# A change to a kernel

A Trainium2 kernel in raw Bass. Each change is traced through the code before it is run; then its result is given, and at the end why.

## The inputs

The reference program's inputs, by name, type and shape:

~~~text
x: float32 [50000, 64]
src: int32 [25000]
dst: int32 [25000]
edge_attr_64: float32 [25000, 64]
L0_gnn_eps: float32 [1]
L0_gnn_W1: float32 [64, 128]
L0_gnn_b1: float32 [128]
L0_gnn_gamma1: float32 [128]
L0_gnn_beta1: float32 [128]
L0_gnn_W2: float32 [128, 64]
L0_gnn_b2: float32 [64]
L0_gnn_gamma2: float32 [64]
L0_gnn_beta2: float32 [64]
L1_gnn_lin1_w: float32 [3, 64, 64]
L1_gnn_lin2_w: float32 [3, 64, 64]
L1_gnn_root_w: float32 [3, 64, 64]
L1_gnn_root_b: float32 [3, 64]
L1_gnn_final_w: float32 [64, 256]
L1_gnn_final_b: float32 [64]
~~~

## The kernel

This version passes the check below. Parts that the changes do not touch are left out, as marked.

~~~python
from contextlib import ExitStack
import concourse.bass as bass
from concourse import mybir
F32 = mybir.dt.float32
F16 = mybir.dt.float16
I32 = mybir.dt.int32
ALU = mybir.AluOpType
ACT = mybir.ActivationFunctionType
AX_X = mybir.AxisListType.X
P = 128
D = 64
N = 50000
E = 25000
C = 196
J = 8
H = J // 2
G = 49
T = G * J
B = C // G
NP = T * P
LAST = (N - (G - 1) * P * J) // J
PAD = NP - 1
LAYERS = 3
# ... lines 24 to 31 stand in the diff
class Chain:
    def __init__(self, eng, sem):
        self.eng, self.sem, self.n = eng, sem, 0
    def add(self, ins):
        self.n += 1
        ins.then_inc(self.sem, 1)
        return self.n
    def link(self, ins):
        self.add(ins)
        self.eng.wait_ge(self.sem, self.n)
class Scope:
    count = 0
    def __init__(self, nc, name):
        Scope.count += 1
        self.nc, self.name, self.ctx = nc, f"{name}{Scope.count}", ExitStack()
        self.sems = []
    def __enter__(self):
        self.ctx.__enter__()
        return self
    def __exit__(self, *a):
        if self.sems:
            self.nc.clear_and_free_semaphores(self.sems)
            self.nc.all_engine_barrier()
        return self.ctx.__exit__(*a)
    def sb(self, name, shape, dt=F32):
        return self.ctx.enter_context(self.nc.sbuf_tensor(f"{self.name}_{name}", shape, dt))
    def ps(self, name, shape, dt=F32):
        return self.ctx.enter_context(self.nc.psum_tensor(f"{self.name}_ps_{name}", shape, dt))
    def sem(self, name):
        self.sems.append(self.nc.alloc_semaphore(name=f"{self.name}_sem_{name}"))
        return self.sems[-1]
def by_group(eng, body, late=0):
    for g in range(8):
        body(g, g % 4)
    with eng.Fori(2, G // 4) as i:
        for s in range(4):
            body(4 * i + s, s)
    for g in range(G - 1, G + late):
        body(g, g % 4)
def past(g, n):
    return not isinstance(g, int) or g >= n
def back(stage, eng, g, s, lag):
    if not isinstance(g, int) or 0 <= g - lag < G:
        stage(eng, g - lag, (s - lag) % 4)
def uses(g, s):
    return (g - s % 2) * 8 + 16
def rows(table, g):
    v = table.rearrange("(g p f) d -> g p (f d)", p=P, f=J)
    return v[bass.ds(g, 1), :, :].rearrange("a p f -> (a p) f")
def outer_rows(nc, x, g):
    if isinstance(g, int) and g == G - 1:
        return x[(G - 1) * P * J:N, :].rearrange("(p f) d -> p (f d)", f=J)
    return rows(x[0:(G - 1) * P * J, :], g)
def lanes(g):
    return LAST if isinstance(g, int) and g == G - 1 else P
class Sorting:
    def __init__(self, nc, s):
        self.key = s.sb("key", [P, 2, C], I32)
        self.tile = s.sb("tile", [P, 2, C])
        self.lane = s.sb("lane", [P, 2, C])
        self.base = s.sb("base", [P, 2, T])
        self.total = s.sb("total", [P, 2, T])
        self.front = s.sb("front", [P, T])
        self.rank = s.sb("rank", [P, C])
        self.spot = s.sb("spot", [P, C], I32)
        self.pay = s.sb("pay", [P, C, 4])
        self.tables = [nc.dram_tensor(f"sorted{d}", (P * C, w), F32, kind="Internal").ap() for d, w in enumerate((W_ROW, 4))]
        self.iota = s.sb("iota", [P, T])
        self.iota16 = s.sb("iota16", [P, T], F16)
        self.offs = s.sb("offs", [1, 1, T], I32)
        self.below = s.sb("below", [P, P], F16)
        self.upto = s.sb("upto", [P, P], F16)
        self.ones = s.sb("ones", [P, T])
        self.row0 = s.sb("row0", [P, P])
        self.row127 = s.sb("row127", [P, P])
def chunk(g, i):
    return 2 * g + i // 2 + (C // 2) * (i % 2)
class Count:
    def __init__(self, nc, k, so, s, d):
        self.nc, self.k, self.so, self.d = nc, k, so, d
# ... lines 112 to 123 left out
        so, d = self.so, self.d
# ... lines 125 to 150 left out
        nc, so, d = self.nc, self.so, self.d
# ... lines 152 to 159 left out
        self.nc, self.k, self.so, self.d = nc, k, so, d
# ... lines 161 to 192 left out
                self.nc.tensor.matmul(self.ps[1 - i % 2][:, 0:T], self.so.upto[:, :], self.oh[:, (slot - 1) % 8, :], start=False, stop=True, skip_group_check=True).then_inc(self.passed, 1)
    def read(self, dve, g, s):
        for i in range(4):
            n = 4 * g + i
            dve.wait_ge(self.prefixed, n + 1)
            if past(g, 1) or i > 0:
                dve.wait_ge(self.ranked, n)
            c = bass.ds(chunk(g, i), 1)
            self.nc.vector.scalar_tensor_tensor(out=self.junk[:, :], in0=self.so.iota[:, :], scalar=self.so.tile[:, self.d, c], in1=self.ps[i % 2][:, 0:T],
                                                op0=ALU.is_equal, op1=ALU.mult, accum_out=self.so.rank[:, c]).then_inc(self.ranked, 1)
    def spots(self, dve):
        nc, so, d = self.nc, self.so, self.d
        ch = Chain(dve, self.order)
        dve.wait_ge(self.ranked, C)
        nc.vector.tensor_copy(so.pay[:, :, 0], so.key[:, 1 - d, :])
        nc.vector.tensor_copy(so.pay[:, :, 1], so.key[:, d, :])
        nc.vector.memset(so.pay[:, :, 2:4], 0.0)
        ch.link(nc.vector.tensor_copy(self.whole[:, :], so.rank[:, :]))
        nc.vector.tensor_scalar(self.part[:, 0, :], self.whole[:, :], 127, None, ALU.bitwise_and)
        ch.link(nc.vector.tensor_scalar(self.part[:, 1, :], self.whole[:, :], 7, None, ALU.logical_shift_right))
        ch.link(nc.vector.tensor_copy(self.part_f[:, :, :], self.part[:, :, :]))
        ch.link(nc.vector.scalar_tensor_tensor(out=self.part_f[:, 1, :], in0=self.part_f[:, 0, :], scalar=float(C), in1=self.part_f[:, 1, :], op0=ALU.mult, op1=ALU.add))
        nc.vector.tensor_copy(so.spot[:, :], self.part_f[:, 1, :])
class Scatter:
    def __init__(self, nc, so, s, d):
        self.nc, self.so, self.d = nc, so, d
        self.w = W_ROW if d == 0 else 4
        self.idx = s.sb("spot_idx", [P, 4, B], I32)
        self.pay = s.sb("spot_pay", [P, 4, B, self.w])
        if d == 0:
            self.attr_staged = s.sem("attr_staged")
        self.staged = s.sem("spot_staged")
        self.seen = s.sem("spot_seen")
        self.scattered = [s.sem(f"scattered{u}") for u in range(4)]
    def stage_attributes(self, act, g, s):
        if past(g, 4):
            act.wait_ge(self.scattered[s], (g - s) * 4 * B)
        self.nc.scalar.copy(self.pay[:, s, :, 0:D], self.so.attr[:, bass.ds(B * g, B), :]).then_inc(self.attr_staged, 1)
    def scatter(self, pool, g, s):
        if past(g, 4):
            pool.wait_ge(self.scattered[s], (g - s) * 4 * B)
        self.nc.gpsimd.tensor_copy(self.idx[:, s, :], self.so.spot[:, bass.ds(B * g, B)])
        self.nc.gpsimd.tensor_copy(self.pay[:, s, :, self.w - 4:self.w], self.so.pay[:, bass.ds(B * g, B), :]).then_inc(self.staged, 1)
        wait_apart(pool, self.staged, g + 1, self.seen)
        if self.d == 0:
            wait_apart(pool, self.attr_staged, g + 1, self.seen)
        for q in range(B):
            self.nc.gpsimd.indirect_dma_start(out=self.so.tables[self.d], out_offset=bass.IndirectOffsetOnAxis(ap=self.idx[:, s, q:q + 1], axis=0), in_=self.pay[:, s, q, :], in_offset=None).then_inc(self.scattered[s], 16)
    def end(self, pool):
        for s in range(4):
            pool.wait_ge(self.scattered[s], ((G - 1 - s) // 4 + 1) * 16 * B)
def rank_first(nc, k, so, src, dst, edge_attr):
    with Scope(nc, "rank") as s:
        t_i = s.sb("t_i", [P, 2, C], I32)
        low_i = s.sb("low_i", [P, 2, C], I32)
        lane_i = s.sb("lane_i", [P, 2, C], I32)
        eq = s.sb("eq", [P, 2])
        iota_i = s.sb("iota_i", [P, T], I32)
        iotap_i = s.sb("iotap_i", [P, 1], I32)
        loaded = s.sem("loaded")
        memset_done = s.sem("memset_done")
        iota_done = s.sem("iota_done")
        v = s.sem("v")
        based = s.sem("base_done")
        attr_cleared = s.sem("attr_cleared")
        attr_here = s.sem("attr_here")
        ct = Count(nc, k, so, s, 0)
        rk = Rank(nc, k, so, s, 0)
        with nc.Block() as block:
            @block.sync
            def _(sp):
                sp.wait_ge(memset_done, 1)
                for d, ends_of in enumerate((dst, src)):
                    sp.dma_start(so.key[0:127, d, :], ends_of[0:127 * C].rearrange("(p c) -> p c", c=C)).then_inc(loaded, 16)
                    sp.dma_start(so.key[127:128, d, 0:E - 127 * C], ends_of[127 * C:E].rearrange("(p c) -> p c", p=1)).then_inc(loaded, 16)
                sp.wait_ge(attr_cleared, 1)
                sp.dma_start(so.attr[0:127, :, :], edge_attr[0:127 * C, :].rearrange("(p c) d -> p c d", c=C)).then_inc(attr_here, 16)
                sp.dma_start(so.attr[127:128, 0:E - 127 * C, :], edge_attr[127 * C:E, :].rearrange("(p c) d -> p c d", p=1)).then_inc(attr_here, 16)
                sp.wait_ge(attr_here, 32)
            @block.gpsimd
# ... lines 273 to 283 stand in the diff
                nc.vector.tensor_copy(k.lanes[:, :], iota_i[:, 0:P])
                nc.vector.tensor_copy(so.iota16[:, :], iota_i[:, :])
                ch.link(nc.vector.tensor_copy(k.iotap[:, :], iotap_i[:, :]))
                nc.vector.tensor_scalar(k.ident[:, :], so.iota[:, 0:P], k.iotap[:, 0:1], None, ALU.is_equal)
                nc.vector.tensor_scalar(so.below[:, :], so.iota[:, 0:P], k.iotap[:, 0:1], None, ALU.is_gt)
                nc.vector.tensor_scalar(so.upto[:, :], so.iota[:, 0:P], k.iotap[:, 0:1], None, ALU.is_le)
                nc.vector.tensor_scalar(eq[:, 0:1], k.iotap[:, :], 0.0, None, ALU.is_equal)
                ch.link(nc.vector.tensor_scalar(eq[:, 1:2], k.iotap[:, :], 127.0, None, ALU.is_equal))
                nc.vector.tensor_scalar(so.row0[:, :], so.ones[:, 0:P], eq[:, 0:1], None, ALU.mult)
                nc.vector.tensor_scalar(so.row127[:, :], so.ones[:, 0:P], eq[:, 1:2], None, ALU.mult)
                dve.wait_ge(loaded, 64)
                nc.vector.tensor_scalar(t_i[:, :, :], so.key[:, :, :], 10, 3, ALU.logical_shift_right, ALU.logical_shift_left)
                nc.vector.tensor_scalar(low_i[:, :, :], so.key[:, :, :], 7, None, ALU.bitwise_and)
                ch.link(nc.vector.tensor_scalar(lane_i[:, :, :], so.key[:, :, :], 3, 127, ALU.logical_shift_right, ALU.bitwise_and))
                ch.link(nc.vector.tensor_tensor(t_i[:, :, :], t_i[:, :, :], low_i[:, :, :], ALU.bitwise_or))
                nc.vector.tensor_copy(so.tile[:, :, :], t_i[:, :, :])
                ch.link(nc.vector.tensor_copy(so.lane[:, :, :], lane_i[:, :, :]))
                by_group(dve, lambda g, s: ct.one_hot(dve, g, s))
                ct.read(dve)
                ct.bases(dve, based)
                dve.wait_ge(based, 1)
                rk.second_start(dve)
                def group(g, s):
                    back(rk.one_hot, dve, g, s, 0)
                    back(rk.read, dve, g, s, 1)
                by_group(dve, group, 1)
                rk.spots(dve)
            @block.tensor
            def _(t):
                by_group(t, lambda g, s: ct.add(t, g, s))
                ct.add_lanes(t)
                rk.begin(t)
                by_group(t, lambda g, s: rk.prefix(t, g, s))
def sorted_tables(nc, k, so, d, rows_of):
    with Scope(nc, "tables") as s:
        key = s.sb("key", [P, C], I32)
        t_i = s.sb("t_i", [P, C], I32)
        low_i = s.sb("low_i", [P, C], I32)
        lane_i = s.sb("lane_i", [P, C], I32)
        lane = s.sb("lane", [P, C])
        tsort = s.sb("tsort", [P, C])
        code = s.sb("code", [P, C])
        code_t = s.sb("code_t", [98, 2, P])
        sel = s.sb("sel", [98, 2, T])
        c0_i = s.sb("c0_i", [P, T], I32)
        c0 = s.sb("c0", [P, T])
        cl_i = s.sb("cl_i", [P, T], I32)
        cl = s.sb("cl", [P, T])
        more = s.sb("more", [P, T])
        ends = s.sb("ends", [P, 2, C])
        cont = s.sb("cont", [P, C])
        ps_e = s.ps("ends", [P, 512])
        ps_x = s.ps("x", [P, 512])
        ps_y = s.ps("y", [P, 512])
        fetched = s.sem("fetched")
        v = s.sem("v")
        code_ready = s.sem("code_ready")
        turned = s.sem("turned")
        sel_ready = s.sem("sel_ready")
        tables_ps = s.sem("tables_ps")
        base, total, pb, keep = so.base[:, d, :], so.total[:, d, :], k.pb[:, d, :], k.keep[:, d, :]
        with nc.Block() as block:
            @block.sync
            def _(sp):
                sp.dma_start(rows_of[:, :, :], so.tables[d].rearrange("(p c) w -> p c w", c=C)).then_inc(fetched, 16)
            @block.vector
            def _(dve):
                ch = Chain(dve, v)
                ch.link(nc.vector.tensor_copy(c0_i[:, :], base))
                ch.link(nc.vector.tensor_scalar(c0_i[:, :], c0_i[:, :], 7, None, ALU.logical_shift_right))
                ch.link(nc.vector.tensor_copy(c0[:, :], c0_i[:, :]))
                ch.link(nc.vector.tensor_scalar(c0[:, :], c0[:, :], float(C - 1), None, ALU.min))
                ch.link(nc.vector.tensor_tensor(cl[:, :], base, total, ALU.add))
                ch.link(nc.vector.tensor_scalar(cl[:, :], cl[:, :], 1.0, 0.0, ALU.subtract, ALU.max))
                ch.link(nc.vector.tensor_copy(cl_i[:, :], cl[:, :]))
                ch.link(nc.vector.tensor_scalar(cl_i[:, :], cl_i[:, :], 7, None, ALU.logical_shift_right))
                ch.link(nc.vector.tensor_copy(cl[:, :], cl_i[:, :]))
                ch.link(nc.vector.tensor_tensor(more[:, :], cl[:, :], c0[:, :], ALU.is_gt))
                ch.link(nc.vector.scalar_tensor_tensor(out=cl[:, :], in0=cl[:, :], scalar=1.0, in1=more[:, :], op0=ALU.add, op1=ALU.mult))
                nc.vector.tensor_scalar(k.offs[:, d, 0, :], c0[0:1, :], float(D), None, ALU.mult)
# ... lines 364 to 404 left out
def warm_up(nc, k, ps, products=WARM_UP):
# ... lines 406 to 915 left out
        self.seen = s.sem("root_seen")
# ... lines 917 to 969 left out
        seen = s.sem("relued_seen")
# ... lines 971 to 1351 left out
        at = layer * 4 * D
        return self.wt[:, at:at + (2 * D if layer == LAYERS else 4 * D)]
    def lin(self, d, layer):
        at = LAYERS * 4 * D + 2 * D + (LAYERS * d + layer) * 2 * D
        return self.wt[:, at:at + 2 * D]
def build(nc, a, out):
    with Scope(nc, "kept") as s:
# ... lines 1359 to 1364 left out
        with Scope(nc, "early") as e:
            so = Sorting(nc, e)
            k.keep_first(e)
            with Scope(nc, "attr") as m:
                so.attr = m.sb("attr", [P, C, D])
# ... lines 1370 to 1409 left out
~~~

## The check

Each version is built for the chip and then run in the instruction-level simulator with its race detector on. The run must end, and the outputs must be finite and agree with the reference within bounds. A version can fail by a data race, a semaphore race, a deadlock, NaN or inf, wrong values, a read of memory that it has not written, or a refusal by the build. The simulator fills memory that was never written with NaN and refuses most reads of bytes that still belong to an earlier tile.

## Change 1, to the kernel above

~~~diff
--- before.py
+++ after.py
@@ -24,8 +24,8 @@
 W_ROW = D + 4
 EPS = 1e-5
 PARAMETER_LOADS = 21
+WARM_UP = 24
 KEEP_WARM = 6
-WARM_UP = 24
 def wait_apart(eng, sem, value, passed):
     eng.wait_ge(sem, value)
     eng.sem_inc(passed, 1)
@@ -273,11 +273,11 @@
             def _(pool):
                 nc.gpsimd.iota(iota_i[:, :], [[1, T]], base=0, channel_multiplier=0).then_inc(iota_done, 1)
                 nc.gpsimd.iota(iotap_i[:, :], [[1, 1]], base=0, channel_multiplier=1).then_inc(iota_done, 1)
+                nc.gpsimd.memset(so.attr[:, :, :], 0.0).then_inc(attr_cleared, 1)
             @block.vector
             def _(dve):
                 ch = Chain(dve, v)
                 nc.vector.memset(so.key[:, :, :], PAD).then_inc(memset_done, 1)
-                nc.vector.memset(so.attr[96:P, :, :], 0.0).then_inc(attr_cleared, 1)
                 ch.link(nc.vector.memset(so.ones[:, :], 1.0))
                 dve.wait_ge(iota_done, 2)
                 nc.vector.tensor_copy(so.iota[:, :], iota_i[:, :])
~~~

### Trace

1. Hunks, in order.
 - Hunk 1 swaps the lines `WARM_UP = 24` and `KEEP_WARM = 6`; no buffer is touched.
 - Hunk 2 adds `nc.gpsimd.memset(so.attr[:, :, :], 0.0).then_inc(attr_cleared, 1)` on Pool after two iotas. It also removes `nc.vector.memset(so.attr[96:P, :, :], 0.0).then_inc(attr_cleared, 1)` from the DVE. Touched: buffer `so.attr`, [128, 196, 64] fp32, and semaphore `attr_cleared`.

2. Names in hunk 1. Is either constant read before its new line? The printed use is `def warm_up(nc, k, ps, products=WARM_UP)`, far below both assignments. The values are still 24 and 6. Nothing changes.

3. Legality of the new instruction. The operand is SBUF, made by `m.sb("attr", [P, C, D])`, whose default dtype is F32. The Trainium skill's GPSIMD page lists `memset` among that engine's operations and forbids only PSUM, which is not involved. The range is partitions 0 to 127 with 196*64 = 12544 elements per partition, exactly the tensor's extent, so no access runs past it. No space is added: the buffer already existed, and it is entered in Scope "attr" before use.

4. Count on `attr_cleared`. Old increments: one, from the DVE. New increments: one, from Pool. The waiter is `sp.wait_ge(attr_cleared, 1)`. With the DVE line removed, only Pool's memset can raise it to 1 among the printed lines, so no second increment can satisfy the wait early. The increment rides on the memset itself, and the GPSIMD page states that an instruction's completion needs all eight cores, with writes landed. A value of 1 therefore means that all 128 partitions are zeroed.

5. Write after write on `so.attr`: can a DMA start over bytes that Pool is still clearing? The old memset covered only partitions 96 to 127, while the new one covers 0 to 127, so the first DMA, to `so.attr[0:127, :, :]`, now overlaps it on all 127 of its partitions. On the sync queue, `sp.wait_ge(attr_cleared, 1)` stands ahead of both attribute DMAs, and neither is issued before it. The second DMA writes partition 127, chunks 0 to E - 127*C - 1, with 25000 - 24892 = 108, so chunks 0 to 107. Chunks 108 to 195 keep the zeros. The two DMAs touch disjoint partitions. The same wait closes both overlaps.

6. Contents at the end. Partitions 0 to 126 hold attributes, partition 127 holds 108 rows of attributes and 88 rows of zeros. That is exactly what the old version left: old partitions 96 to 126 were also overwritten. `sp.wait_ge(attr_here, 32)` gathers 16 + 16, the full count of both DMAs, so the sync engine does not finish the block with data in flight.

7. Neighbours on Pool. The queue is now iota into `iota_i`, iota into `iotap_i`, memset of `so.attr`. The three outputs are separate tensors and the memset reads nothing, so the missing barrier between Q7 cores, which the GPSIMD page warns of, has no reader to harm. The iotas come first, so `dve.wait_ge(iota_done, 2)` still gets 1 + 1 = 2 without depending on the memset.

8. Neighbours on the DVE. Now `memset(so.key)` is followed directly by `ch.link(memset(so.ones))`. The removed line was not passed to `ch`, so `Chain.n` is still 1 after the `ones` link, and every later chain value is unchanged. Did the removed memset stand as a spacer for some read after write? The next DVE read of `so.key` is after `dve.wait_ge(loaded, 64)`, and those DMAs wait on `memset_done`, which rides on the key memset. `so.ones` is waited on by its own link. No spacing was needed.

9. Deadlock. Pool's printed body waits on nothing. Sync waits for `memset_done` from the DVE's first instruction, issues four key loads (4*16 = 64 for `loaded`), then waits for Pool. The DVE waits for `iota_done` and `loaded`, both issued before sync needs `attr_cleared`. No cycle exists.

10. Other users of `so.attr`. Its printed reader is `stage_attributes`, on the scalar engine in `Scatter`. No engine body printed in `rank_first` other than Pool and sync touches it. Lines 1370 to 1409, which order the calls, are left out. On leaving `rank_first`'s scope, `clear_and_free_semaphores` is reached after the block, with the increment already consumed by sync's wait and an `all_engine_barrier` following.

11. Weighing. No fault was found. The riskiest new access is Pool's clearing of partitions 0 to 95 ahead of the attribute load, and `sp.wait_ge(attr_cleared, 1)` orders it. The forecast is that the version passes.

Verdict before the run: it passes the check (chance of passing: 96 in 100).

### Result

The version passed the check.

## Why change 1 passed

A near version failed with a data race:

~~~text
RaceCondition: Serialization hazard (Pool instruction with Q7 core 6 writing SBUF partitions 96-111 then Pool instruction with Q7 core 0 writing SBUF partitions 96-111): the earlier instruction is Pool instruction #7 and engine Pool is only synchronized with Pool instructions through #4 when the current instruction issues; two Q7 cores both reading, or both writing, the same 16 SBUF partitions at the same time can corrupt data and hang the Pool engine (seen on trn2 hardware). Make the Pool engine wait for the earlier instruction's completion before it issues the current one.
Earlier instruction:
[cut]
~~~

From that version to this one:

~~~diff
--- before.py
+++ after.py
@@ -25,6 +25,6 @@
 EPS = 1e-5
 PARAMETER_LOADS = 21
+WARM_UP = 24
 KEEP_WARM = 6
-WARM_UP = 24
 def wait_apart(eng, sem, value, passed):
     eng.wait_ge(sem, value)
@@ -274,5 +274,5 @@
                 nc.gpsimd.iota(iota_i[:, :], [[1, T]], base=0, channel_multiplier=0).then_inc(iota_done, 1)
                 nc.gpsimd.iota(iotap_i[:, :], [[1, 1]], base=0, channel_multiplier=1).then_inc(iota_done, 1)
-                nc.gpsimd.memset(so.attr[96:P, :, :], 0.0).then_inc(attr_cleared, 1)
+                nc.gpsimd.memset(so.attr[:, :, :], 0.0).then_inc(attr_cleared, 1)
             @block.vector
             def _(dve):
~~~

The place that could most easily have broken is the Pool queue: two iotas and then the new memset, with no wait between them. The rule comes from the message: two Q7 cores must not write the same 16 partitions at once, unless Pool waits for the earlier instruction. In a Pool compute instruction the cores are counted from the operand's start partition.

`iota_i` and `iotap_i` start at partition 0, so core 6 writes partitions 96-111. In the near version the memset was `so.attr[96:P, :, :]`, whose start is 96, so core 0 wrote 96-111. The message names exactly those two cores and that block, with Pool synchronized only through #4 while the earlier instruction is #7 (likely one of the iotas; no line is printed for the id).

`so.attr[:, :, :]` starts at 0, so core 6 again serves 96-111 and takes its shares one after the other. Different tensors make no difference, because the hazard goes by partitions.

The wider memset overlaps the attribute load on partitions 0 to 127; `sp.wait_ge(attr_cleared, 1)` stands before both DMAs. The old memset ran on the DVE, where no Q7 core takes part.

On a chip. No chip run of this version is shown, and a pass in the simulator leaves that open.

The trace in hindsight. The forecast was right, but the step meant to clear the Pool neighbours gave a wrong cause. Step 7 is false: "The three outputs are separate tensors and the memset reads nothing, so the missing barrier between Q7 cores ... has no reader to harm". Two writers suffice: different cores writing the same 16 partitions are the hazard, in any tensors. What closes it is that all three instructions start at partition 0. The same reason would have passed the near version.

Steps 4 and 5 hold and close the overlap with the DMA; 25000 - 24892 = 108 and 196 - 108 = 88 recount correctly. Step 10 leaned on left-out lines for the order of calls, and said so. The result settles the doubts about ordering and contents for the simulator only.

To carry over. When an instruction moves to Pool or its slice changes, compare the operands' start partitions with those of earlier Pool instructions not yet waited for: unequal starts can put two Q7 cores on the same 16 partitions, even in different tensors.
